# Five-slot probability ring in the attention phase, with context and row-sum matmuls issued in pairs and the dispatch staging buffers made smaller

A Trainium2 kernel in raw Bass for eight cores, reviewed for correctness before it was run.

## The reference

~~~python
import numpy as np
import jax
import jax.numpy as jnp
def _softmax(x, axis=-1):
    return jax.nn.softmax(x, axis=axis)
def _gelu(x):
    return jax.nn.gelu(x, approximate=True)
def _silu(x):
    return jax.nn.silu(x)
def _sigmoid(x):
    return jax.nn.sigmoid(x)
def _layernorm(x, axis=-1, eps=1e-5):
    m = jnp.mean(x, axis=axis, keepdims=True)
    v = jnp.var(x, axis=axis, keepdims=True)
    return (x - m) / jnp.sqrt(v + eps)
def _scatter_add(tgt, idx, src, axis=0):
    return tgt.at[idx].add(src)
def _segment_sum(src, seg, n):
    return jax.ops.segment_sum(src, seg, n)
kernel_name = 'mk_prb_d1_jaxref_1024_d5c7aa'
def setup_inputs(seed: int = 0):
    np.random.seed(seed)
    _w = jnp.asarray
    def _L0_attn_setup():
        import jax, jax.numpy as jnp
        import numpy as np
        B, S, D_IN, D_OUT, H = (4, 2048, 1024, 1024, 16)
        HD = D_OUT // H
        key = jax.random.key(seed)
        ks = jax.random.split(key, 6)
        s = 1.0 / np.sqrt(D_IN)
        return {'x': jax.random.normal(ks[0], (B, S, D_IN), dtype=jnp.float32), 'Wq': jax.random.uniform(ks[1], (D_IN, D_OUT), jnp.float32, -s, s), 'Wk': jax.random.uniform(ks[2], (D_IN, D_OUT), jnp.float32, -s, s), 'Wv': jax.random.uniform(ks[3], (D_IN, D_OUT), jnp.float32, -s, s), 'Wo': jax.random.uniform(ks[4], (D_OUT, D_OUT), jnp.float32, -s, s), 'bo': jax.random.uniform(ks[5], (D_OUT,), jnp.float32, -s, s)}
    _L0_attn_in = _L0_attn_setup()
    def _L0_ffn_setup():
        import jax, jax.numpy as jnp
        import numpy as np
        H = 1024
        I = 512
        E = 8
        K = 2
        SI = I * 2
        B, S = (2, 1024)
        def _mlp(x, gw, uw, dw):
            return jax.nn.silu(x @ gw.T) * (x @ uw.T) @ dw.T
        key = jax.random.key(seed)
        ks = jax.random.split(key, 9)
        s = 0.02
        return {'x': jax.random.normal(ks[0], (B, S, H), jnp.float32), 'gate_w': jax.random.normal(ks[1], (E, H), jnp.float32) * s, 'lb_bias': jnp.zeros((E,), jnp.float32), 'expert_gate_w': jax.random.normal(ks[2], (E, I, H), jnp.float32) * s, 'expert_up_w': jax.random.normal(ks[3], (E, I, H), jnp.float32) * s, 'expert_down_w': jax.random.normal(ks[4], (E, H, I), jnp.float32) * s, 'shared_gate_w': jax.random.normal(ks[5], (SI, H), jnp.float32) * s, 'shared_up_w': jax.random.normal(ks[6], (SI, H), jnp.float32) * s, 'shared_down_w': jax.random.normal(ks[7], (H, SI), jnp.float32) * s}
    _L0_ffn_in = _L0_ffn_setup()
    _d = {
        "L0_attn_x": _L0_attn_in["x"],
        "L0_attn_Wq": _L0_attn_in["Wq"],
        "L0_attn_Wk": _L0_attn_in["Wk"],
        "L0_attn_Wv": _L0_attn_in["Wv"],
        "L0_attn_Wo": _L0_attn_in["Wo"],
        "L0_attn_bo": _L0_attn_in["bo"],
        "L0_ffn_gate_w": _L0_ffn_in["gate_w"],
        "L0_ffn_lb_bias": _L0_ffn_in["lb_bias"],
        "L0_ffn_expert_gate_w": _L0_ffn_in["expert_gate_w"],
        "L0_ffn_expert_up_w": _L0_ffn_in["expert_up_w"],
        "L0_ffn_expert_down_w": _L0_ffn_in["expert_down_w"],
        "L0_ffn_shared_gate_w": _L0_ffn_in["shared_gate_w"],
        "L0_ffn_shared_up_w": _L0_ffn_in["shared_up_w"],
        "L0_ffn_shared_down_w": _L0_ffn_in["shared_down_w"],
    }
    _x0 = _d["L0_attn_x"]
    _d["L0_attn_x"] = jax.random.normal(jax.random.fold_in(jax.random.key(seed), 1), (2, 8192, 1024), dtype=_x0.dtype)
    del _x0
    return _d
def reference(L0_attn_x, L0_attn_Wq, L0_attn_Wk, L0_attn_Wv, L0_attn_Wo, L0_attn_bo, L0_ffn_gate_w, L0_ffn_lb_bias, L0_ffn_expert_gate_w, L0_ffn_expert_up_w, L0_ffn_expert_down_w, L0_ffn_shared_gate_w, L0_ffn_shared_up_w, L0_ffn_shared_down_w):
    def _L0_attn_ref(x, Wq, Wk, Wv, Wo, bo):
        import jax, jax.numpy as jnp
        import numpy as np
        B, S, D_IN, D_OUT, H = (4, 2048, 1024, 1024, 16)
        HD = D_OUT // H
        b, n, _ = x.shape
        q = (x @ Wq).reshape(b, n, H, HD).transpose(0, 2, 1, 3)
        k = (x @ Wk).reshape(b, n, H, HD).transpose(0, 2, 1, 3)
        v = (x @ Wv).reshape(b, n, H, HD).transpose(0, 2, 1, 3)
        scores = jnp.einsum('bhqd,bhkd->bhqk', q, k) / np.sqrt(HD).astype(np.float32)
        causal = jnp.tril(jnp.ones((n, n), dtype=bool))
        scores = jnp.where(causal, scores, -jnp.inf)
        attn = jax.nn.softmax(scores, axis=-1)
        ctx = jnp.einsum('bhqk,bhkd->bhqd', attn, v)
        ctx = ctx.transpose(0, 2, 1, 3).reshape(b, n, D_OUT)
        return ctx @ Wo + bo
    def _L0_ffn_ref(x, gate_w, lb_bias, expert_gate_w, expert_up_w, expert_down_w, shared_gate_w, shared_up_w, shared_down_w):
        import jax, jax.numpy as jnp
        import numpy as np
        H = 1024
        I = 512
        E = 8
        K = 2
        SI = I * 2
        B, S = (2, 1024)
        def _mlp(x, gw, uw, dw):
            return jax.nn.silu(x @ gw.T) * (x @ uw.T) @ dw.T
        b, s, h = x.shape
        xf = x.reshape(-1, h)
        logits = xf @ gate_w.T + lb_bias
        scores = jax.nn.sigmoid(logits.astype(jnp.float32))
        topw, topi = jax.lax.top_k(scores, K)
        topw = (topw / (topw.sum(-1, keepdims=True) + 1e-08)).astype(x.dtype)
        out = jnp.zeros_like(xf)
        for e in range(E):
            m = topi == e
            sel = m.any(axis=-1)
            cnt = m.sum()
            wmean = (topw * m).sum() / jnp.maximum(cnt, 1).astype(topw.dtype)
            y = _mlp(xf, expert_gate_w[e], expert_up_w[e], expert_down_w[e])
            out = out + jnp.where(sel[:, None], y * wmean, jnp.zeros((), x.dtype))
        out = out.reshape(b, s, h)
        out = out + _mlp(x, shared_gate_w, shared_up_w, shared_down_w)
        return out
    x = L0_attn_x
    xn = _layernorm(x, axis=-1)
    x = x + _L0_attn_ref(xn, L0_attn_Wq, L0_attn_Wk, L0_attn_Wv, L0_attn_Wo, L0_attn_bo) + _L0_ffn_ref(xn, L0_ffn_gate_w, L0_ffn_lb_bias, L0_ffn_expert_gate_w, L0_ffn_expert_up_w, L0_ffn_expert_down_w, L0_ffn_shared_gate_w, L0_ffn_shared_up_w, L0_ffn_shared_down_w)
    return x
~~~

## The kernel before

This version passed the check below.

Parts that the change does not touch are left out, as marked.

~~~python
import numpy as np
import concourse.bass as bass
import concourse.bacc as bacc
import concourse.mybir as mybir
from concourse.bass_utils import run_bass_kernel_spmd
from contextlib import ExitStack
F32 = mybir.dt.float32
BF16 = mybir.dt.bfloat16
I32 = mybir.dt.int32
U32 = mybir.dt.uint32
AF = mybir.ActivationFunctionType
ALU = mybir.AluOpType
AX = mybir.AxisListType
D = 1024
NH = 16
HD = 64
NE = 8
IE = 512
EXP_SHIFT = 2.0
LN_EPS = 1e-5
def units_of(g):
    units = [[(kt, 0, 0)] for kt in range(16 * g)]
# ... lines 23 to 27 left out
class SelfCount:
    def __init__(self, eng, sem):
        self.eng = eng
        self.sem = sem
        self.n = 0
    def inc(self, ins):
        ins.then_inc(self.sem, 1)
        self.n += 1
    def settle(self):
        self.eng.wait_ge(self.sem, self.n)
def build_nc(S=8192):
    T = S // 4
    PFX = S
    NKT = PFX // 128
    NQT = T // 128
    NQB = T // 512
    NCH = S // 512
    NCHO = T // 512
    NT = 2 * S // 128
    NBLK = (2 * T - NE) // 256 + NE
    WE = 24 * IE
    UNITS = [units_of(g) for g in range(NQB)]
    NU = [len(u) for u in UNITS]
    NUH = sum(NU)
    NGRP = 8 * NQB
    nc = bacc.Bacc("TRN2", target_bir_lowering=False,
                   dynamic_dma_scratch_size=16384)
    x_b = nc.dram_tensor("x_b", [D, S], F32, kind="ExternalInput")
    x_o = nc.dram_tensor("x_o", [D, S], F32, kind="ExternalInput")
    x_own = nc.dram_tensor("x_own", [T, D], F32, kind="ExternalInput")
    wq = nc.dram_tensor("wq", [D, D], F32, kind="ExternalInput")
    wk = nc.dram_tensor("wk", [D, D], F32, kind="ExternalInput")
    wv = nc.dram_tensor("wv", [D, D], F32, kind="ExternalInput")
    wo = nc.dram_tensor("wo", [D, D], F32, kind="ExternalInput")
    bo = nc.dram_tensor("bo", [1, D], F32, kind="ExternalInput")
    gwT = nc.dram_tensor("gwT", [D, NE], F32, kind="ExternalInput")
    lb = nc.dram_tensor("lb", [1, NE], F32, kind="ExternalInput")
    wexp = nc.dram_tensor("wexp", [NE, 128, WE], F32, kind="ExternalInput")
    sgwT = nc.dram_tensor("sgwT", [D, 2 * IE], F32, kind="ExternalInput")
    suwT = nc.dram_tensor("suwT", [D, 2 * IE], F32, kind="ExternalInput")
    sdwT = nc.dram_tensor("sdwT", [2 * IE, D], F32, kind="ExternalInput")
    msk = nc.dram_tensor("msk", [128, 32], F32, kind="ExternalInput")
    y = nc.dram_tensor("y", [T, D], F32, kind="ExternalOutput")
    k_spill = nc.dram_tensor("k_spill", [8, 128, PFX], BF16, kind="Internal")
    v_spill = nc.dram_tensor("v_spill", [8, 128, NKT * 128], BF16, kind="Internal")
    wbf = nc.dram_tensor("wbf", [NE, 128, WE], BF16, kind="Internal")
    xs = nc.dram_tensor("xs", [NBLK * 256, D], BF16, kind="Internal")
    ys = nc.dram_tensor("ys", [NBLK * 256, D], F32, kind="Internal")
    xsT_d = nc.dram_tensor("xsT_d", [NBLK, 128, 8 * 256], BF16, kind="Internal")
    r_spill = nc.dram_tensor("r_spill", [T, D], F32, kind="Internal")
    es = ExitStack()
    def sb(st, name, shape, dtype):
        return st.enter_context(nc.sbuf_tensor(name, shape, dtype))
    def ps(st, name, shape, dtype=F32):
        return st.enter_context(nc.psum_tensor(name, shape, dtype))
    def sem(name):
        return es.enter_context(nc.semaphore(name))
# ... lines 85 to 106 left out
    QW = 8 * T + 8 * D
# ... lines 108 to 110 left out
    with ExitStack() as m:
# ... lines 112 to 142 left out
        tri = sb(m, "tri", [128, 128], BF16)
        biot = sb(m, "biot", [1, NBLK], F32)
        ebm = sb(m, "ebm", [1, NBLK * NE], F32)
        ebf = sb(m, "ebf", [1, NBLK], F32)
        mmo = sb(m, "mmo", [128, NQT * NE], BF16)
        nb8 = sb(m, "nb8", [128, NE], F32)
# ... lines 149 to 168 left out
        psM2 = ps(m, "psM2", [128, 512])
        psTt = ps(m, "psTt", [128, 512])
        psK = [ps(m, f"psK{i}", [128, 512]) for i in range(2)]
        psV = [ps(m, f"psV{i}", [128, 512]) for i in range(2)]
    cw = sb(es, "cw", [128, 8 * T + 8 * D], BF16)
    ctxT = cw[:, 0:8 * T]
    wo_sb = cw[:, 8 * T:8 * T + 8 * D]
    with ExitStack() as m:
        l_sb = sb(m, "l_sb", [128, 512], F32)
        rl_sb = sb(m, "rl_sb", [128, 512], F32)
        xf = [sb(m, f"xf{i}", [128, D], F32) for i in range(2)]
        kring, vring = [], []
        for i in range(2):
            kring.append(sb(m, f"kring{i}", [128, PFX], BF16))
            vring.append(sb(m, f"vring{i}", [128, PFX], BF16))
        xt = [wq_sb[:, (4 + i) * 1024:(5 + i) * 1024] for i in range(4)]
        xst = [wq_sb[:, (4 + 2 * i) * 1024:(6 + 2 * i) * 1024] for i in range(2)]
        pt = [wq_sb[:, i * 1024:(i + 1) * 1024] for i in range(4)]
        psO = [ps(m, f"psO{i}", [128, 512]) for i in range(2)]
        psL = [ps(m, f"psL{i}", [128, 512]) for i in range(2)]
        psS = [ps(m, f"psS{i}", [128, 1024]) for i in range(2)]
    with ExitStack() as m:
        wgu = [qw[:, i * 16 * IE:(i + 1) * 16 * IE] for i in range(2)]
        wdn = [qw[:, (32 + 8 * i) * IE:(40 + 8 * i) * IE] for i in range(2)]
        sgw = cw[:, 0:8 * 2 * IE]
        suw = cw[:, 8 * 2 * IE:16 * 2 * IE]
        sdw = cw[:, 16 * 2 * IE:16 * 2 * IE + 8 * D]
        xr = [sb(m, f"xr{i}", [128, D], F32) for i in range(3)]
        xsT = [sb(m, f"xsT{i}", [128, 8 * 256], BF16) for i in range(2)]
        sg_buf = [sb(m, f"sg{i}", [128, 512], BF16) for i in range(2)]
        h_sb = [sb(m, f"h{i}", [128, 4 * 256], BF16) for i in range(2)]
        ysb = [sb(m, f"ysb{i}", [128, D], F32) for i in range(4)]
        hs_sb = [sb(m, f"hs{i}", [128, 8 * 512], BF16) for i in range(2)]
# ... lines 202 to 237 left out
    s_rstd = sem("s_rstd")
    s_lg = sem("s_lg")
    s_sig = sem("s_sig")
    s_rt = sem("s_rt")
    s_ws = sem("s_ws")
    s_sc = sem("s_sc")
    s_wmean = sem("s_wmean")
    s_mm = sem("s_mm")
    s_disp = sem("s_disp")
    s_mmo = sem("s_mmo")
    s_cum = sem("s_cum")
    s_cumc = sem("s_cumc")
    s_idx = sem("s_idx")
    s_xf = [sem(f"s_xf{i}") for i in range(2)]
    s_xt = sem("s_xt")
    s_scat = [sem(f"s_scat{i}") for i in range(4)]
    s_zero = sem("s_zero")
    s_xst = [sem(f"s_xst{i}") for i in range(2)]
    s_xsd = [sem(f"s_xsd{i}") for i in range(2)]
    s_wbf = sem("s_wbf")
    s_ring = [sem(f"s_ring{i}") for i in range(2)]
    s_smm = sem("s_smm")
    s_exp = sem("s_exp")
    s_msk = sem("s_msk")
    s_pav = sem("s_pav")
    s_grp = sem("s_grp")
    s_lc = sem("s_lc")
    s_lb = sem("s_lb")
    s_rl = sem("s_rl")
    s_ctx = sem("s_ctx")
    s_xl = [sem(f"s_xl{i}") for i in range(3)]
    s_xst3 = [sem(f"s_xst3{i}") for i in range(3)]
    s_wo = sem("s_wo")
    s_bo = sem("s_bo")
# ... lines 272 to 293 left out
    def beside(b):
        return pieces[len(pieces) * b // NBLK:len(pieces) * (b + 1) // NBLK]
    gu_order = [("r", 0, 0), ("r", 0, 1)]
    d_order = []
    for b in range(NBLK):
        if b + 1 < NBLK:
            gu_order += [("r", b + 1, 0), ("r", b + 1, 1)]
        gu_order += [("s", tb, i) for kind, tb, i in beside(b) if kind == "gu"]
# ... lines 302 to 307 left out
    def unit0(q):
        return (q // NQB) * NUH + sum(NU[:q % NQB])
    def masked0(q, u):
        return 9 * q + u - (NU[q % NQB] - 9)
    def pool_program(g):
# ... lines 313 to 337 left out
        g.iota(iot[:, :], [[32, 4], [1, 10]], channel_multiplier=0,
               allow_small_or_imprecise_dtypes=True).then_inc(s_const, 1)
        g.iota(iop[:, :], [[1, 1]], channel_multiplier=1,
               allow_small_or_imprecise_dtypes=True).then_inc(s_const, 1)
        g.memset(eps_col[:, :], LN_EPS).then_inc(s_const, 1)
        g.wait_ge(s_const, 9)
# ... lines 344 to 356 left out
        g.iota(desc8[:, :], [[-1, NE]], base=NE, channel_multiplier=0,
               allow_small_or_imprecise_dtypes=True).then_inc(s_const, 1)
        g.iota(thr8[:, :], [[256, NE]], channel_multiplier=0,
               allow_small_or_imprecise_dtypes=True).then_inc(s_const, 1)
        g.iota(lt64[:, :], [[-1, NE], [1, NE]], channel_multiplier=0,
               allow_small_or_imprecise_dtypes=True).then_inc(s_const, 1)
        g.iota(iotj[:, :], [[1, 128]], channel_multiplier=0,
               allow_small_or_imprecise_dtypes=True).then_inc(s_const, 1)
        g.iota(biot[:, :], [[1, NBLK]], channel_multiplier=0,
               allow_small_or_imprecise_dtypes=True).then_inc(s_const, 1)
        g.wait_ge(s_const, 21)
        for row, half in ((0, 0), (32, 1), (64, 0), (96, 1)):
            g.memset(sel_f[row:row + 1, half * 64:half * 64 + 64], 1.0).then_inc(s_const, 1)
        g.wait_ge(s_const, 25)
        for ci in range(NCH):
# ... lines 372 to 380 left out
            if ci == NCH - 2:
                g.wait_ge(s_strip, 2 * NCH)
                load_w(wq_sb, wq, s_wq)
        g.wait_ge(s_vev, 8 * NCH)
        g.wait_ge(s_idx, 3)
        g.wait_ge(s_kst[0], 16 * NCH)
        g.wait_ge(s_kst[1], 16 * NCH)
        g.wait_ge(s_vst[0], 16 * NCH)
        g.wait_ge(s_vst[1], 16 * NCH)
        load_w(wo_sb, wo, s_wo)
        g.wait_ge(s_zero, 16 * NCH)
        def scatter(tt):
            g.wait_ge(s_xt, tt + 1)
            for idx in (idx1, idx2):
                g.indirect_dma_start(
                    out=xs[:, :], out_offset=bass.IndirectOffsetOnAxis(ap=idx[:, tt:tt + 1], axis=0),
                    in_=xt[tt % 4], in_offset=None).then_inc(s_scat[tt % 4], 16)
        def round_weights(half):
            at = half * 64 * WE
            g.dma_start(out=bass.AP(wbf, at, [[WE, 64], [2048, 6], [1, 2048]]),
                        in_=bass.AP(wexp, at, [[WE, 64], [2048, 6], [1, 2048]])
                        ).then_inc(s_wbf, 16)
        for q in range(NGRP):
            for u in range(NU[q % NQB] - 9, NU[q % NQB]):
                n = unit0(q) + u
                at = 8 * T + (n % 4) * 1024
                g.wait_ge(s_exp, n + 1)
                unit = UNITS[q % NQB][u]
                if len(unit) == 1:
                    own = bass.AP(qw, at, [[QW, 128], [512, 2], [1, 32]])
                    by = bass.AP(msk_sb, 0, [[32, 128], [0, 2], [1, 32]])
                else:
                    own = bass.AP(qw, at, [[QW, 128], [512, 2], [unit[1][2], 2], [1, 32]])
                    by = bass.AP(msk_sb, 0, [[32, 128], [0, 2], [0, 2], [1, 32]])
                g.tensor_tensor(own, own, by, ALU.mult).then_inc(s_msk, 1)
            if 2 <= q < NQT + 2:
                scatter(q - 2)
            if q < 2 * NE:
                round_weights(q)
        g.wait_ge(s_pav, 8 * NUH)
        g.wait_ge(s_ctx, NGRP)
        g.dma_start(out=bo_sb[:, :], in_=bo[:, :]).then_inc(s_bo, 16)
# ... lines 423 to 432 left out
        for i in range(4):
            g.wait_ge(s_yst[i], 16 * len(range(i, 2 * NBLK, 4)))
        for tt in range(NQT):
            if tt >= 2:
                g.wait_ge(s_c1, tt - 1)
                g.wait_ge(s_c2, tt - 1)
            for k, idx in enumerate((idx1, idx2)):
                g.indirect_dma_start(
                    out=gat[2 * (tt % 2) + k][:, :], out_offset=None, in_=ys[:, :],
                    in_offset=bass.IndirectOffsetOnAxis(ap=idx[:, tt:tt + 1], axis=0)
                    ).then_inc(s_gat[tt % 2], 16)
    def pe_program(t):
        def strips(idx):
            ci, other = idx // 2, idx % 2
            if other:
                src = xoth[ci % 2]
                t.wait_ge(s_xr[ci % 2], 16 * (ci // 2 + 1))
            else:
                src = xch[ci % 2]
                t.wait_ge(s_xb[ci % 2], 16 * (ci // 2 + 1))
            if idx:
                t.wait_ge(s_st, idx)
            for dc in range(8):
                at = 32 * (dc % 4)
                t.matmul(psSt[at:at + 32, :], stat_w[:, dc * 32:(dc + 1) * 32],
                         src[:, dc * 512:(dc + 1) * 512], start=(dc < 4), stop=False,
                         tile_position=(0, at), skip_group_check=True)
            for dc in range(8):
# ... lines 461 to 463 left out
                ins = t.matmul(psSt[at:at + 32, :], sq_w[:, :],
                               x2[dc // 4][:, (dc % 4) * 512:(dc % 4 + 1) * 512],
                               start=False, stop=(dc >= 4),
                               tile_position=(0, at), skip_group_check=True)
            ins.then_inc(s_strip, 1)
        def broadcast(ci):
            t.wait_ge(s_st, 2 * ci + 1)
# ... lines 471 to 473 left out
            t.matmul(psM2[:, :], sel_q[:, :], st_sb[:, :],
                     start=True, stop=True).then_inc(s_bc, 1)
        def by_token(idx):
            t.wait_ge(s_st, idx + 1)
            if idx:
                t.wait_ge(s_ttc, idx)
            for j in range(4):
                ins = t.matmul(psTt[:, 10 * j:10 * j + 10], st_sb[:, 128 * j:128 * j + 128],
                               sel10[:, :], start=True, stop=True)
            ins.then_inc(s_tt, 1)
        def k_block(ci, hp):
            n = ci * 8 + hp
            if n >= 2:
                t.wait_ge(s_kev, n - 1)
            for dc in range(8):
                ins = t.matmul(psK[n % 2][:, :],
                               wk_sb[:, dc * D + hp * 128: dc * D + hp * 128 + 128],
                               xnp[ci % 2][:, dc * 512:(dc + 1) * 512],
                               start=(dc == 0), stop=(dc == 7))
            ins.then_inc(s_kmm, 1)
        def v_block(ci, j):
            gi, jt = j // 4, j % 4
# ... lines 496 to 498 left out
            for dc in range(8):
                ins = t.matmul(psV[n % 2][:, :],
                               xnp[ci % 2][:, dc * 512 + jt * 128: dc * 512 + jt * 128 + 128],
                               wv_sb[:, dc * D + gi * 512: dc * D + gi * 512 + 512],
                               start=(dc == 0), stop=(dc == 7))
            ins.then_inc(s_vmm, 1)
        t.wait_ge(s_const, 11)
        t.wait_ge(s_sel, 16)
# ... lines 507 to 514 left out
        t.matmul(psV[0][:, 0:NE], ones_row_f[:, :], lb_sb[:, :],
                 start=True, stop=True).then_inc(s_cs, 1)
        t.wait_ge(s_wk, 32)
        t.wait_ge(s_csb, 2)
# ... lines 519 to 536 left out
        def dispatch_counts():
            t.wait_ge(s_ws, 2)
            t.matmul(psM2[0:1, 0:16], ones_col_f[:, :], wsum[:, :],
                     start=True, stop=True).then_inc(s_sc, 1)
            t.wait_ge(s_mmo, 1)
            t.matmul(psTt[:, 0:NQT * NE], tri[:, :], mmo[:, :], start=True, stop=True)
            t.matmul(psM1[:, 0:NQT * NE], ones_mat[:, :], mmo[:, :],
                     start=True, stop=True).then_inc(s_cum, 1)
        t.wait_ge(s_wq, 32)
        t.wait_ge(s_own, NCH)
# ... lines 547 to 549 left out
        for n in range(8 * NCHO):
            hp, tc = n // NCHO, n % NCHO
            t.wait_ge(s_kev, NCH * 8 + n - 1)
            for dc in range(8):
                ins = t.matmul(
                    psK[n % 2][:, :],
                    wq_sb[:, dc * D + hp * 128: dc * D + hp * 128 + 128],
                    xn_own[:, dc * T + tc * 512: dc * T + tc * 512 + 512],
                    start=(dc == 0), stop=(dc == 7))
            ins.then_inc(s_kmm, 1)
            if n == 5 * NCHO:
                dispatch_counts()
        t.wait_ge(s_kev, NCH * 8 + 8 * NCHO)
        t.wait_ge(s_vev, 8 * NCH)
        def scores(q, u):
            g, rb = q % NQB, (q // NQB) % 2
            n = unit0(q) + u
            qcol = (q // NQB) * T + g * 512
            if n >= 2:
                t.wait_ge(s_exp, n - 1)
            for kt, q0, c0 in UNITS[g][u]:
                for h in range(2):
                    ins = t.matmul(
                        psS[n % 2][:, h * 512 + c0: h * 512 + c0 + 512 - q0],
                        kring[rb][h * 64:h * 64 + 64, kt * 128:kt * 128 + 128],
                        q_sb[h * 64:h * 64 + 64, qcol + q0: qcol + 512],
                        start=True, stop=True, tile_position=(64 * h, 0))
            ins.then_inc(s_smm, 1)
        def context(q, u):
            g, rb = q % NQB, (q // NQB) % 2
            n = unit0(q) + u
            t.wait_ge(s_exp, n + 1)
            if n == 0:
                t.wait_ge(s_cumc, 2)
                t.wait_ge(s_wmean, 1)
            if u >= NU[g] - 9:
                t.wait_ge(s_msk, masked0(q, u) + 1)
            if u == 0 and q >= 2:
                t.wait_ge(s_ctx, q - 1)
            for kt, q0, c0 in UNITS[g][u]:
                for h in range(2):
                    t.matmul(psO[q % 2][h * 64:h * 64 + 64, q0:512],
                             vring[rb][:, kt * 128 + h * 64: kt * 128 + h * 64 + 64],
                             pt[n % 4][:, h * 512 + c0: h * 512 + c0 + 512 - q0],
                             start=(u == 0), stop=False, tile_position=(0, 64 * h),
                             skip_group_check=True)
        def row_sums(q, u, strip):
            g = q % NQB
            n = unit0(q) + u
            for kt, q0, c0 in UNITS[g][u]:
                for h in range(2):
                    at = 32 * (strip + h)
                    ins = t.matmul(psL[q % 2][at:at + 32, q0:512], ones_blk[:, :],
                                   pt[n % 4][:, h * 512 + c0: h * 512 + c0 + 512 - q0],
                                   start=(u == strip // 2), stop=False, tile_position=(0, at),
                                   skip_group_check=True)
            return ins
        def close(q):
            g = q % NQB
            rows = 64 if g == 0 else 128
            t.wait_ge(s_lc, q + 1)
            t.matmul(psL[q % 2][:, :], sel_f[0:rows, :], l_sb[0:rows, :],
                     start=True, stop=True, skip_group_check=True).then_inc(s_lb, 1)
        order = [(q, u) for q in range(NGRP) for u in range(NU[q % NQB])]
        for n in range(len(order) + 2):
            if n < len(order):
                q, u = order[n]
                if u == 0 and q % NQB == 0:
                    hp = q // NQB
                    t.wait_ge(s_ring[hp % 2], 32 * (hp // 2 + 1))
                scores(q, u)
            if n >= 2:
                q, u = order[n - 2]
                full = NU[q % NQB] - 9
                context(q, u)
                if u >= full:
                    ins = row_sums(q, u, 0)
                    ins.then_inc(s_pav, 1)
                elif u % 2 == 1:
                    row_sums(q, u - 1, 0).then_inc(s_pav, 1)
                    row_sums(q, u, 2).then_inc(s_pav, 1)
                if u == NU[q % NQB] - 1:
                    t.drain().then_inc(s_grp, 1)
                if q >= 1 and u == 4:
                    close(q - 1)
        close(NGRP - 1)
        t.wait_ge(s_ctx, NGRP)
        t.wait_ge(s_wo, 32)
        for tt in range(NQT):
            for hc in range(2):
                n = tt * 2 + hc
                if n >= 2:
                    t.wait_ge(s_r, n - 1)
                for dc in range(8):
                    t.matmul(psY[hc][:, :],
                             ctxT[:, dc * T + tt * 128: dc * T + tt * 128 + 128],
                             wo_sb[:, dc * D + hc * 512: dc * D + hc * 512 + 512],
                             start=(dc == 0), stop=False)
                if n == 0:
                    t.wait_ge(s_bo, 16)
                t.matmul(psY[hc][:, :], ones_row_bf[:, :],
                         bo_sb[:, hc * 512: hc * 512 + 512], start=False,
                         stop=True).then_inc(s_o, 1)
        t.wait_ge(s_wmean, 4)
        t.matmul(psWM[:, :], ones_row_f[:, :], wmean_row[:, :],
                 start=True, stop=True).then_inc(s_wmb, 1)
        def gate_up(b):
            w = b % 2
            t.wait_ge(s_wgu[w], 16 * (b // 2 + 1))
            t.wait_ge(s_xsT[w], 16 * (b // 2 + 1))
            for pair in range(2):
                n = gu_at[("r", b, pair)]
                if n >= 2:
                    t.wait_ge(s_silu, n - 1)
                    t.wait_ge(s_h, n - 1)
                for dst, at in ((psGx[n % 2], 0), (psUx[n % 2], 8 * IE)):
                    for half in range(2):
                        ic = 2 * pair + half
                        for dc in range(8):
                            col = at + dc * IE + ic * 128
                            ins = t.matmul(dst[:, half * 256:half * 256 + 256],
                                           wgu[w][:, col:col + 128],
                                           xsT[w][:, dc * 256:(dc + 1) * 256],
                                           start=(dc == 0), stop=(dc == 7))
                ins.then_inc(s_gu, 1)
        def down_free(d, hc):
            if d == 0:
                t.wait_ge(s_r, 2 * NQT)
            elif d_order[d - 1][0] == "r":
                before = sum(1 for item in d_order[:d] if item[0] == "r")
                if hc == 0:
                    t.wait_ge(s_ya, before)
                else:
                    t.wait_ge(s_yv, before)
            else:
                before = sum(1 for item in d_order[:d] if item[0] == "s")
                t.wait_ge(s_shd, 2 * (before - 1) + hc + 1)
        def down(b):
# ... lines 688 to 690 left out
            for j in range(2):
                for hc in range(2):
                    down_free(d_at[("r", b, j)], hc)
                    for ic in range(4):
                        ins = t.matmul(psD[hc][:, :],
                                       h_sb[w][:, ic * 256 + j * 128: ic * 256 + j * 128 + 128],
                                       wdn[w][:, ic * D + hc * 512: ic * D + hc * 512 + 512],
                                       start=(ic == 0), stop=(ic == 3))
                    ins.then_inc(s_d, 1)
        def shared_gate_up(tb, ic):
            n = gu_at[("s", tb, ic)]
            t.wait_ge(s_silu, n - 1)
            t.wait_ge(s_h, n - 1)
            for dst, w in ((psGx[n % 2], sgw), (psUx[n % 2], suw)):
                for dc in range(8):
                    ins = t.matmul(dst[:, :],
                                   w[:, dc * 2 * IE + ic * 128: dc * 2 * IE + ic * 128 + 128],
                                   xn_own[:, dc * T + tb * 512: dc * T + tb * 512 + 512],
                                   start=(dc == 0), stop=(dc == 7))
            ins.then_inc(s_gu, 1)
        def shared_down(tb, j):
            t.wait_ge(s_h, gu_at[("s", tb, 7)] + 1)
            for hc in range(2):
                down_free(d_at[("s", tb, j)], hc)
                for ic in range(8):
                    ins = t.matmul(psD[hc][:, :],
                                   hs_sb[tb % 2][:, ic * 512 + j * 128: ic * 512 + j * 128 + 128],
                                   sdw[:, ic * D + hc * 512: ic * D + hc * 512 + 512],
                                   start=(ic == 0), stop=(ic == 7))
                ins.then_inc(s_d, 1)
        gate_up(0)
        t.wait_ge(s_shw, 48)
# ... lines 723 to 737 left out
    def act_program(a):
# ... lines 739 to 815 left out
                v_copy(ci, j)
            if ci == NCH - 2:
                a.wait_ge(s_rvar, 1)
                a.activation(tvar[:, :], tvar[:, :], AF.Sqrt,
                             bias=eps_col[:, :]).then_inc(s_rstd, 1)
        for n in range(8 * NCHO):
            hp, tc = n // NCHO, n % NCHO
            a.wait_ge(s_kmm, NCH * 8 + n + 1)
            a.copy(q_sb[:, hp * T + tc * 512: hp * T + tc * 512 + 512],
                   psK[n % 2][:, :]).then_inc(s_kev, 1)
        for q in range(NGRP):
            for u, unit in enumerate(UNITS[q % NQB]):
                n = unit0(q) + u
                wide = 512 - unit[0][1] if len(unit) == 1 else 512
                a.wait_ge(s_smm, n + 1)
                if n >= 4:
                    a.wait_ge(s_pav, n - 3)
                a.activation(bass.AP(qw, 8 * T + (n % 4) * 1024, [[QW, 128], [512, 2], [1, wide]]),
                             bass.AP(psS[n % 2], 0, [[1024, 128], [512, 2], [1, wide]]),
                             AF.Exp, scale=0.125, bias=-EXP_SHIFT).then_inc(s_exp, 1)
        def silu(n):
            gb = n % 2
            a.wait_ge(s_gu, n + 1)
            if n >= 2:
                a.wait_ge(s_h, n - 1)
            a.activation(sg_buf[gb][:, :], psGx[gb][:, :], AF.Silu).then_inc(s_silu, 1)
        def left_half(b, j):
            n = 2 * b + j
            a.wait_ge(s_d, 2 * d_at[("r", b, j)] + 1)
            if n >= 4:
                a.wait_ge(s_yst[n % 4], 16 * (n // 4))
            a.copy(ysb[n % 4][:, 0:512], psD[0][:, :]).then_inc(s_ya, 1)
        silu(0)
        silu(1)
        for b in range(NBLK):
            if b + 1 < NBLK:
                silu(gu_at[("r", b + 1, 0)])
                silu(gu_at[("r", b + 1, 1)])
# ... lines 854 to 857 left out
            left_half(b, 1)
        for n in range(gu_at[("s", NCHO // 2, 0)], len(gu_order)):
            silu(n)
    def dve_program(v):
# ... lines 862 to 864 left out
        v.wait_ge(s_const, 11)
        st.inc(v.tensor_scalar(iot[:, :], iot[:, :], iop[:, :], None, ALU.is_equal))
        st.settle()
        st.inc(v.tensor_tensor(iot[:, 0:20], iot[:, 0:20], iot[:, 20:40], ALU.add))
# ... lines 869 to 1018 left out
        dp.settle()
        dp.inc(v.tensor_scalar(off8[:, :], cum8[:, :], 256.0, None, ALU.mult))
        dp.inc(v.tensor_tensor(nb8[:, :], nb8[:, :], cum8[:, :], ALU.add))
        dp.settle()
# ... lines 1023 to 1025 left out
        dp.inc(v.tensor_tensor(ebm.ap().rearrange("p (b e) -> p b e", e=NE),
                               bass.AP(biot, 0, [[NBLK, 1], [1, NBLK], [0, NE]]),
                               bass.AP(nb8, 0, [[NE, 1], [0, NBLK], [1, NE]]), ALU.is_ge))
        dp.settle()
        dp.inc(v.tensor_tensor(tot, m1o[:, :], pos, ALU.mult))
# ... lines 1031 to 1043 left out
        v.wait_ge(s_wmean, 1)
        v.tensor_scalar(sc_row[:, 8:16], sc_row[:, 8:16], 1.0, None,
                        ALU.max).then_inc(s_wmean, 1)
        v.wait_ge(s_wmean, 2)
# ... lines 1048 to 1051 left out
        for q in range(NGRP):
            hp, g = q // NQB, q % NQB
            rows = 64 if g == 0 else 128
            v.wait_ge(s_grp, q + 1)
            if q:
                v.wait_ge(s_lb, q)
            v.tensor_copy(l_sb[0:rows, :], psL[q % 2][0:rows, :]).then_inc(s_lc, 1)
            v.wait_ge(s_lb, q + 1)
            if q:
                v.wait_ge(s_ctx, q)
            v.reciprocal(rl_sb[:, :], psL[q % 2][:, :]).then_inc(s_rl, 1)
            v.wait_ge(s_rl, q + 1)
            v.tensor_tensor(ctxT[:, hp * T + g * 512: hp * T + g * 512 + 512],
                            psO[q % 2][:, :], rl_sb[:, :], ALU.mult).then_inc(s_ctx, 1)
            if 1 <= q <= NQT:
                tt = q - 1
                v.wait_ge(s_xf[tt % 2], 16 * (tt // 2 + 1))
                v.wait_ge(s_mm, 256)
                if tt >= 4:
                    v.wait_ge(s_scat[tt % 4], 32 * (tt // 4))
                v.tensor_scalar(xt[tt % 4], xf[tt % 2][:, :], rs_o[:, tt:tt + 1],
                                nm_o[:, tt:tt + 1], ALU.mult, ALU.add).then_inc(s_xt, 1)
        for n in range(NQT * 2):
            tt, hc = n // 2, n % 2
            if hc == 0:
                v.wait_ge(s_xl[tt % 3], 16 * (tt // 3 + 1))
            v.wait_ge(s_o, n + 1)
            half = xr[tt % 3][:, hc * 512:hc * 512 + 512]
            v.tensor_tensor(half, psY[hc][:, :], half, ALU.add).then_inc(s_r, 1)
        v.wait_ge(s_wmb, 1)
        tokens = ctmp.ap().rearrange("p (t e) -> p t e", e=NE)
        for k, (mask, coef) in enumerate(((m1o, coef1), (m2o, coef2))):
            if k:
                v.wait_ge(s_coef, 2)
            v.tensor_tensor(tokens, mask.ap().rearrange("p (t e) -> p t e", e=NE),
                            bass.AP(psWM, 0, [[NE, 128], [0, NQT], [1, NE]]),
# ... lines 1088 to 1094 left out
        def expert_hidden(b):
            for pair in range(2):
                if b >= 2 and pair == 0:
                    v.wait_ge(s_d, 2 * d_at[("r", b - 2, 1)] + 2)
                hidden(gu_at[("r", b, pair)], h_sb[b % 2][:, pair * 512:pair * 512 + 512])
# ... lines 1100 to 1105 left out
        def shared_hidden(tb, ic):
            if tb >= 2 and ic == 0:
                v.wait_ge(s_d, 2 * d_at[("s", tb - 2, 3)] + 2)
            hidden(gu_at[("s", tb, ic)], hs_sb[tb % 2][:, ic * 512:(ic + 1) * 512])
# ... lines 1110 to 1117 left out
        expert_hidden(0)
        for b in range(NBLK):
            if b + 1 < NBLK:
                expert_hidden(b + 1)
            for kind, tb, i in beside(b):
# ... lines 1123 to 1128 left out
        HT = NQT // 2
# ... lines 1130 to 1153 left out
    def sp_program(sy):
# ... lines 1155 to 1174 left out
        for j in range(4):
            for mask, dst in ((x2[0], m1o), (x2[1], m2o)):
                sy.dma_start(out=dst[32 * j:32 * j + 32, :].rearrange("p (t e) -> p t e", e=NE),
                             in_=bass.AP(mask, j * NE, [[2048, 32], [8 * NE, NQT], [1, NE]])
                             ).then_inc(s_mm, 16)
            for stat, dst in ((rs_t, rs_o), (nm_t, nm_o)):
                sy.dma_start(out=dst[32 * j:32 * j + 32, :],
                             in_=stat[0:32, j * NQT:(j + 1) * NQT]).then_inc(s_mm, 16)
# ... lines 1183 to 1187 left out
        def load_pair(hp):
            rb = hp % 2
            if hp >= 2:
                sy.wait_ge(s_pav, NUH * (hp - 1))
            sy.dma_start(out=kring[rb][:, :],
                         in_=bass.AP(k_spill, hp * 128 * PFX, [[PFX, 128], [1, PFX]])
# ... lines 1194 to 1197 left out
        load_pair(0)
        sy.wait_ge(s_mm, 256)
        for tt in range(2):
            sy.dma_start(out=xf[tt][:, :], in_=x_own[tt * 128:(tt + 1) * 128, :]
                         ).then_inc(s_xf[tt], 16)
        sy.wait_ge(s_sc, 1)
        sy.wait_ge(s_idx, 3)
        sy.wait_ge(s_wmean, 1)
        load_pair(1)
        for tt in range(2, NQT):
            sy.wait_ge(s_xt, tt - 1)
            sy.dma_start(out=xf[tt % 2][:, :], in_=x_own[tt * 128:(tt + 1) * 128, :]
                         ).then_inc(s_xf[tt % 2], 16)
            if tt % NQB == NQB - 1:
                load_pair(tt // NQB + 2)
        for i in range(4):
            sy.wait_ge(s_scat[i], 32 * NQT // 4)
        for b in range(NBLK + 1):
            if b < NBLK:
                if b >= 2:
                    sy.wait_ge(s_xsd[b % 2], 16 * (b // 2))
                sy.dma_start(out=xst[b % 2].rearrange("p (c t) -> p c t", c=8),
                             in_=xs[b * 256:(b + 1) * 256, :], transpose=True
                             ).then_inc(s_xst[b % 2], 16)
            if b:
                sy.wait_ge(s_xst[(b - 1) % 2], 16 * ((b - 1) // 2 + 1))
                sy.dma_start(out=bass.AP(xsT_d, (b - 1) * 128 * 2048, [[2048, 128], [1, 2048]]),
                             in_=xst[(b - 1) % 2]).then_inc(s_xsd[(b - 1) % 2], 16)
            if b == NBLK // 4:
                load_pair(6)
            if b == 5 * NBLK // 8:
                load_pair(7)
        sy.wait_ge(s_pav, 8 * NUH)
        sy.wait_ge(s_ctx, NGRP)
        def tile_from(k):
            i = k % 3
            if k >= 3:
                sy.wait_ge(s_xst3[i], 16 * (k // 3))
            if k < NQT:
                src = x_own[k * 128:(k + 1) * 128, :]
            else:
                if k < NQT + HT:
                    tt, last = k - NQT, k - NQT
                else:
                    tt = k - NQT - HT
                    last = NQT + tt if tt < HT else tt
                sy.wait_ge(s_xst3[last % 3], 16 * (last // 3 + 1))
                src = r_spill[tt * 128:(tt + 1) * 128, :]
            sy.dma_start(out=xr[i][:, :], in_=src).then_inc(s_xl[i], 16)
        HT = NQT // 2
        for k in range(3):
            tile_from(k)
        sy.wait_ge(s_wbf, 16 * 2 * NE)
        for i in range(2):
            sy.wait_ge(s_xsd[i], 16 * len(range(i, NBLK, 2)))
        sp_g = sy.alloc_register("sp_g")
        sp_d = sy.alloc_register("sp_d")
        def load_gate_up(b):
            w = b % 2
            sy.reg_load(sp_g, ebi[0:1, b:b + 1])
            if b >= 2:
                sy.wait_ge(s_gu, gu_at[("r", b - 2, 1)] + 1)
            sy.dma_start(out=wgu[w], in_=bass.AP(wbf, sp_g, [[WE, 128], [1, 16 * IE]])
                         ).then_inc(s_wgu[w], 16)
            sy.dma_start(out=xsT[w][:, :],
                         in_=bass.AP(xsT_d, b * 128 * 2048, [[2048, 128], [1, 2048]])
                         ).then_inc(s_xsT[w], 16)
        def load_down(b):
            w = b % 2
            sy.reg_load(sp_d, ebi[0:1, b:b + 1])
# ... lines 1268 to 1286 left out
        def store_outputs(b):
            for n in (2 * b, 2 * b + 1):
                sy.wait_ge(s_ya, n + 1)
                sy.wait_ge(s_yv, n + 1)
                sy.dma_start(out=ys[n * 128:(n + 1) * 128, :], in_=ysb[n % 4][:, :]
                             ).then_inc(s_yst[n % 4], 16)
        for b in range(NBLK):
            if 1 <= b and b + 1 < NBLK:
                load_gate_up(b + 1)
            if b + 1 < NBLK:
                load_down(b + 1)
            for kind, tb, i in beside(b):
# ... lines 1299 to 1311 left out
        for i in range(3):
            sy.wait_ge(s_xst3[i], 16 * len(range(i, 2 * NQT + HT, 3)))
    with es, nc.Block() as block:
        @block.tensor
# ... lines 1316 to 1333 left out
def make_in_maps(inputs):
    x = np.asarray(inputs["L0_attn_x"], np.float32)
    B, S, _ = x.shape
# ... lines 1337 to 1372 left out
def kernel(**inputs):
    x = np.asarray(inputs["L0_attn_x"])
    B, S, _ = x.shape
# ... lines 1376 to 1383 left out
~~~

## The change

The attention loop now runs further ahead. Exponentiated scores go into a ring of five slots instead of four, and the tensor engine issues scores every trip, two context units on odd trips and two row-sum units on even trips, so that matmuls of one tiling stay together. Masked units now alternate between the two row-sum strip pairs as the full units do. The fifth slot is paid for by cutting the token staging ring from four tiles to three and the transpose staging from two tiles to one.

~~~diff
--- before.py
+++ after.py
@@ -180,11 +180,11 @@
         kring, vring = [], []
         for i in range(2):
             kring.append(sb(m, f"kring{i}", [128, PFX], BF16))
             vring.append(sb(m, f"vring{i}", [128, PFX], BF16))
-        xt = [wq_sb[:, (4 + i) * 1024:(5 + i) * 1024] for i in range(4)]
-        xst = [wq_sb[:, (4 + 2 * i) * 1024:(6 + 2 * i) * 1024] for i in range(2)]
-        pt = [wq_sb[:, i * 1024:(i + 1) * 1024] for i in range(4)]
+        xt = [wq_sb[:, (5 + i) * 1024:(6 + i) * 1024] for i in range(3)]
+        xst = wq_sb[:, 5 * 1024:7 * 1024]
+        pt = [wq_sb[:, i * 1024:(i + 1) * 1024] for i in range(5)]
         psO = [ps(m, f"psO{i}", [128, 512]) for i in range(2)]
         psL = [ps(m, f"psL{i}", [128, 512]) for i in range(2)]
         psS = [ps(m, f"psS{i}", [128, 1024]) for i in range(2)]
     with ExitStack() as m:
@@ -249,12 +249,12 @@
     s_cumc = sem("s_cumc")
     s_idx = sem("s_idx")
     s_xf = [sem(f"s_xf{i}") for i in range(2)]
     s_xt = sem("s_xt")
-    s_scat = [sem(f"s_scat{i}") for i in range(4)]
+    s_scat = [sem(f"s_scat{i}") for i in range(3)]
     s_zero = sem("s_zero")
-    s_xst = [sem(f"s_xst{i}") for i in range(2)]
-    s_xsd = [sem(f"s_xsd{i}") for i in range(2)]
+    s_xst = sem("s_xst")
+    s_xsd = sem("s_xsd")
     s_wbf = sem("s_wbf")
     s_ring = [sem(f"s_ring{i}") for i in range(2)]
     s_smm = sem("s_smm")
     s_exp = sem("s_exp")
@@ -393,18 +393,18 @@
             g.wait_ge(s_xt, tt + 1)
             for idx in (idx1, idx2):
                 g.indirect_dma_start(
                     out=xs[:, :], out_offset=bass.IndirectOffsetOnAxis(ap=idx[:, tt:tt + 1], axis=0),
-                    in_=xt[tt % 4], in_offset=None).then_inc(s_scat[tt % 4], 16)
+                    in_=xt[tt % 3], in_offset=None).then_inc(s_scat[tt % 3], 16)
         def round_weights(half):
             at = half * 64 * WE
             g.dma_start(out=bass.AP(wbf, at, [[WE, 64], [2048, 6], [1, 2048]]),
                         in_=bass.AP(wexp, at, [[WE, 64], [2048, 6], [1, 2048]])
                         ).then_inc(s_wbf, 16)
         for q in range(NGRP):
             for u in range(NU[q % NQB] - 9, NU[q % NQB]):
                 n = unit0(q) + u
-                at = 8 * T + (n % 4) * 1024
+                at = 8 * T + (n % 5) * 1024
                 g.wait_ge(s_exp, n + 1)
                 unit = UNITS[q % NQB][u]
                 if len(unit) == 1:
                     own = bass.AP(qw, at, [[QW, 128], [512, 2], [1, 32]])
@@ -589,9 +589,9 @@
             for kt, q0, c0 in UNITS[g][u]:
                 for h in range(2):
                     t.matmul(psO[q % 2][h * 64:h * 64 + 64, q0:512],
                              vring[rb][:, kt * 128 + h * 64: kt * 128 + h * 64 + 64],
-                             pt[n % 4][:, h * 512 + c0: h * 512 + c0 + 512 - q0],
+                             pt[n % 5][:, h * 512 + c0: h * 512 + c0 + 512 - q0],
                              start=(u == 0), stop=False, tile_position=(0, 64 * h),
                              skip_group_check=True)
         def row_sums(q, u, strip):
             g = q % NQB
@@ -599,9 +599,9 @@
             for kt, q0, c0 in UNITS[g][u]:
                 for h in range(2):
                     at = 32 * (strip + h)
                     ins = t.matmul(psL[q % 2][at:at + 32, q0:512], ones_blk[:, :],
-                                   pt[n % 4][:, h * 512 + c0: h * 512 + c0 + 512 - q0],
+                                   pt[n % 5][:, h * 512 + c0: h * 512 + c0 + 512 - q0],
                                    start=(u == strip // 2), stop=False, tile_position=(0, at),
                                    skip_group_check=True)
             return ins
         def close(q):
@@ -610,29 +610,28 @@
             t.wait_ge(s_lc, q + 1)
             t.matmul(psL[q % 2][:, :], sel_f[0:rows, :], l_sb[0:rows, :],
                      start=True, stop=True, skip_group_check=True).then_inc(s_lb, 1)
         order = [(q, u) for q in range(NGRP) for u in range(NU[q % NQB])]
-        for n in range(len(order) + 2):
+        for n in range(len(order) + 5):
             if n < len(order):
                 q, u = order[n]
                 if u == 0 and q % NQB == 0:
                     hp = q // NQB
                     t.wait_ge(s_ring[hp % 2], 32 * (hp // 2 + 1))
                 scores(q, u)
-            if n >= 2:
-                q, u = order[n - 2]
-                full = NU[q % NQB] - 9
-                context(q, u)
-                if u >= full:
-                    ins = row_sums(q, u, 0)
-                    ins.then_inc(s_pav, 1)
-                elif u % 2 == 1:
-                    row_sums(q, u - 1, 0).then_inc(s_pav, 1)
-                    row_sums(q, u, 2).then_inc(s_pav, 1)
-                if u == NU[q % NQB] - 1:
-                    t.drain().then_inc(s_grp, 1)
-                if q >= 1 and u == 4:
-                    close(q - 1)
+            if n % 2 == 1:
+                for m in (n - 3, n - 2):
+                    if 0 <= m < len(order):
+                        context(*order[m])
+            else:
+                for m in (n - 4, n - 3):
+                    if 0 <= m < len(order):
+                        q, u = order[m]
+                        row_sums(q, u, 2 * (u % 2) if q % NQB else 0).then_inc(s_pav, 1)
+                        if u == NU[q % NQB] - 1:
+                            t.drain().then_inc(s_grp, 1)
+                        if q >= 1 and u == 4:
+                            close(q - 1)
         close(NGRP - 1)
         t.wait_ge(s_ctx, NGRP)
         t.wait_ge(s_wo, 32)
         for tt in range(NQT):
@@ -827,11 +826,11 @@
             for u, unit in enumerate(UNITS[q % NQB]):
                 n = unit0(q) + u
                 wide = 512 - unit[0][1] if len(unit) == 1 else 512
                 a.wait_ge(s_smm, n + 1)
-                if n >= 4:
-                    a.wait_ge(s_pav, n - 3)
-                a.activation(bass.AP(qw, 8 * T + (n % 4) * 1024, [[QW, 128], [512, 2], [1, wide]]),
+                if n >= 5:
+                    a.wait_ge(s_pav, n - 4)
+                a.activation(bass.AP(qw, 8 * T + (n % 5) * 1024, [[QW, 128], [512, 2], [1, wide]]),
                              bass.AP(psS[n % 2], 0, [[1024, 128], [512, 2], [1, wide]]),
                              AF.Exp, scale=0.125, bias=-EXP_SHIFT).then_inc(s_exp, 1)
         def silu(n):
             gb = n % 2
@@ -1066,11 +1065,11 @@
             if 1 <= q <= NQT:
                 tt = q - 1
                 v.wait_ge(s_xf[tt % 2], 16 * (tt // 2 + 1))
                 v.wait_ge(s_mm, 256)
-                if tt >= 4:
-                    v.wait_ge(s_scat[tt % 4], 32 * (tt // 4))
-                v.tensor_scalar(xt[tt % 4], xf[tt % 2][:, :], rs_o[:, tt:tt + 1],
+                if tt >= 3:
+                    v.wait_ge(s_scat[tt % 3], 32 * (tt // 3))
+                v.tensor_scalar(xt[tt % 3], xf[tt % 2][:, :], rs_o[:, tt:tt + 1],
                                 nm_o[:, tt:tt + 1], ALU.mult, ALU.add).then_inc(s_xt, 1)
         for n in range(NQT * 2):
             tt, hc = n // 2, n % 2
             if hc == 0:
@@ -1209,21 +1208,18 @@
             sy.dma_start(out=xf[tt % 2][:, :], in_=x_own[tt * 128:(tt + 1) * 128, :]
                          ).then_inc(s_xf[tt % 2], 16)
             if tt % NQB == NQB - 1:
                 load_pair(tt // NQB + 2)
-        for i in range(4):
-            sy.wait_ge(s_scat[i], 32 * NQT // 4)
-        for b in range(NBLK + 1):
-            if b < NBLK:
-                if b >= 2:
-                    sy.wait_ge(s_xsd[b % 2], 16 * (b // 2))
-                sy.dma_start(out=xst[b % 2].rearrange("p (c t) -> p c t", c=8),
-                             in_=xs[b * 256:(b + 1) * 256, :], transpose=True
-                             ).then_inc(s_xst[b % 2], 16)
+        for i in range(3):
+            sy.wait_ge(s_scat[i], 32 * len(range(i, NQT, 3)))
+        for b in range(NBLK):
             if b:
-                sy.wait_ge(s_xst[(b - 1) % 2], 16 * ((b - 1) // 2 + 1))
-                sy.dma_start(out=bass.AP(xsT_d, (b - 1) * 128 * 2048, [[2048, 128], [1, 2048]]),
-                             in_=xst[(b - 1) % 2]).then_inc(s_xsd[(b - 1) % 2], 16)
+                sy.wait_ge(s_xsd, 16 * b)
+            sy.dma_start(out=xst.rearrange("p (c t) -> p c t", c=8),
+                         in_=xs[b * 256:(b + 1) * 256, :], transpose=True).then_inc(s_xst, 16)
+            sy.wait_ge(s_xst, 16 * (b + 1))
+            sy.dma_start(out=bass.AP(xsT_d, b * 128 * 2048, [[2048, 128], [1, 2048]]),
+                         in_=xst).then_inc(s_xsd, 16)
             if b == NBLK // 4:
                 load_pair(6)
             if b == 5 * NBLK // 8:
                 load_pair(7)
@@ -1247,10 +1243,9 @@
         HT = NQT // 2
         for k in range(3):
             tile_from(k)
         sy.wait_ge(s_wbf, 16 * 2 * NE)
-        for i in range(2):
-            sy.wait_ge(s_xsd[i], 16 * len(range(i, NBLK, 2)))
+        sy.wait_ge(s_xsd, 16 * NBLK)
         sp_g = sy.alloc_register("sp_g")
         sp_d = sy.alloc_register("sp_d")
         def load_gate_up(b):
             w = b % 2
~~~

## The check

The check is the build for the chip, then a run in the instruction-level simulator with its race detector on. The run must end, and the outputs must be finite and agree with the reference within bounds. The ways it can end:

A. it passes
B. a data race: two accesses to the same memory (SBUF, PSUM or DRAM) that nothing orders, a PSUM bank conflict among them
C. a semaphore race: a wait that different increments can meet, or an increment or clear that is not ordered with a wait and can change what the wait sees
D. deadlock or hang: instructions wait on each other for ever, whether the build finds the cycle, the simulator stops, or the run times out
E. NaN or inf turns up in an output or on the way
F. wrong values: finite, but they differ from the reference by more than the check allows
G. a read of memory that was never written or still holds another tile's data, or an access out of bounds
H. the build refuses the kernel: no space, an operand or instruction that the hardware rules do not allow, or a check of the builder such as low-precision accumulation
I. the chip stops the program with an error

## The review, before the run

With S=8192: T=2048, NQT=16, NQB=4, NGRP=32 and NBLK=23. NU is 9, 25, 41, 57, so NUH=132 and there are 1056 units.

**Space in `wq_sb` (8192 columns).** `pt` takes 0..5119, `xt` takes 5120..8191 and `xst` takes 5120..7167. `pt` is disjoint from both others. `xst` overlaps only `xt[0]` and `xt[1]`. The exp and mask offsets both use `(n % 5) * 1024`, and both matmul readers use `pt[n % 5]`.

**Loop coverage.** Trip n=3 runs contexts 0 and 1, and trip n=4 runs row sums 0 and 1. Contexts 1054 and 1055 fall at n=1057, and their row sums at n=1058. `len(order) + 5` covers both. Each unit increments `s_pav` once, in unit order, so `8 * NUH` is reached exactly.

**`pt` reuse.** Exp n waits `s_pav` >= n-4, so row sums through n-5 are done. Context n-5 came earlier on the same in-order engine and had waited for the mask. The slot is free.

**Deadlock between PE and ACT.** Exp n needs row sums n-5, issued by trip n-1 at the latest. Trips up to n-1 need exps only up to n-3, through `scores` (`s_exp` >= n-1) and the newest context, n-2 of its own trip. There is no cycle.

**Pairs across group boundaries.** NU is odd, so a pair can hold the last unit of q and the first of q+1. Context (q+1, 0) waits `s_ctx` >= q, which needs `close(q - 1)`, issued after row sums of (q, 4). By then row sums have reached at least two units before the start of q+1. The shortest group has 9 units, so that is (q, 7) or later. That same wait frees `psO` and `psL` of parity q+1 before the later row sums start there. The drain still follows all contexts and row sums of its group.

**Row-sum strips.** For g>0, `2 * (u % 2)` gives strip 0 at u=0 and strip 2 at u=1. `start=(u == strip // 2)` fires on both, and both are full-width units because at least 16 full units come first. The strips lie in separate 32-partition quadrants, which the PSUM page of the Trainium skill treats as independent for the written bits. For g=0 only strip 0 is used, which matches `rows = 64`. `sel_f` adds rows 0 and 64, and rows 32 and 96, so masked units on strip 2 are still counted.

**First use of PSUM.** Context 0 still carries the `s_cumc` and `s_wmean` waits and precedes every row sum. The extra early `scores(3)` touches `psS[1]`, which `scores(1)` already wrote.

**`xt` ring.** The DVE waits `s_scat[tt % 3]` >= 32*(tt//3), exactly the earlier scatters of that slot at two DMAs of 16 each. Scatter tt-3 sits in Pool group tt-1. The DVE reaches this wait only after `s_ctx` of group tt+1, whose masks Pool issues later still. There is no cycle. The final SP waits are 192, 160 and 160, for 6, 5 and 5 tiles.

**`xst`.** The transpose waits `s_xsd` >= 16*b and the store waits `s_xst` >= 16*(b+1). One DMA is in flight on each semaphore. `s_xsd` >= 16*23 precedes the weight loads that reuse `qw`. `load_pair(6)` at b=5 and `load_pair(7)` at b=14 stay inside `range(NBLK)`.

**K/V ring.** `load_pair` waits `s_pav` >= NUH*(hp-1), which still means every context of pair hp-2 is done. When scores of a new pair wait for `s_ring`, row sums trail by only a few units, so the load is already free to run.

**Numerics.** Operands and dtypes are unchanged; only the order of the fp32 row-sum additions differs.

The place that deserves least trust is the group-boundary pairing with `close`, followed by any use of `wq_sb` or the renamed semaphores in lines not shown. The shown lines close the first.

A 0.87, B 0.04, C 0.01, D 0.04, E 0.005, F 0.02, G 0.005, H 0.01, I 0.00

Forecast: A

## The result

The version passed the check. It also gave the right result on a Trainium2 chip.

## Which parts matter

Each of these was run through the same check:

- the change without its part at lines 184 to 256 (from `xt = [wq_sb[:, (4 + i) * 1024:(5 + i) * 1024] for i in range(4)]`) of the kernel before: was refused by the build ("IndexError: list index out of range /   line 1310, in build_nc: @block.tensor /   line 1312, in _: pe_program(t)")
- the change without its part at lines 614 to 634 (from `for n in range(len(order) + 2):`) of the kernel before: passed the check
- the change without its part at lines 1213 to 1252 (from `for i in range(4):`) of the kernel before: was refused by the build ("IndexError: list index out of range /   line 1375, in kernel: nc = build_nc(S) /   line 1326, in build_nc: @block.sync")

## Why

The version holds because every reuse still waits on the last reader, and no engine waits on work that comes later in its own program. Slips marked "not run" come from reading the code.

**Probability ring.** Exp n writes slot `n % 5` after `a.wait_ge(s_pav, n - 4)`, so row sums through n-5 are done. Context n-5 came earlier on PE and had itself waited on `s_exp` and, for masked units, `s_msk`. One unit less in that wait (`n - 5`) would no longer cover the row sums of n-5; exp n would then rest on `a.wait_ge(s_smm, n + 1)`, which is met by scores that PE issues after those row sums (not run).

**PE against ACT.** Context pair (2k, 2k+1) is issued at trip 2k+3 and its row sums at trip 2k+4. Row sums n-5 therefore come at trip n-1 at the latest. Everything on PE through that trip needs only exps through n-3, so exp n waits on nothing that waits on exp n.

**Loop end.** There are 1056 units. Contexts 1054 and 1055 fall at trip 1057 and their row sums at 1058, inside `range(len(order) + 5)`. Had the bound stayed at `+ 2`, trip 1058 and the last `t.drain().then_inc(s_grp, 1)` would be missing. PE would then stop in `close(NGRP - 1)` on `s_lc`, while DVE waited on `s_grp` (not run).

**Group boundaries.** NU is odd, so one pair can hold the last unit of q and the first of q+1. In code order, context (q+1, 0) with its `s_ctx` wait then stands before row sums (q, last). That wait needs `close(q - 1)`, which is issued after row sums (q, 4). Row sums have by then reached (q, NU-2), which is (q, 7) in the shortest group, so the close stands earlier. Issuing the close at u == 8 would put it behind the wait in a nine-unit group that starts at an even unit, and PE would wait for its own later instruction (not run).

**Row-sum strips.** `2 * (u % 2) if q % NQB else 0` starts strip 0 at u = 0 and strip 2 at u = 1, in different 32-partition quadrants. For g = 0 `close` reads only 64 rows, and the `else 0` keeps all sums there. Without it the odd units of those groups would be left out of the denominator (not run).

**Staging.** `pt` ends at column 5119, and `xt` and `xst` begin at 5120. `xst` overlaps `xt[0]` and `xt[1]`, and the SP waits on `s_scat` for 192, 160 and 160 stand before the first transpose. With one `xst` tile, `sy.wait_ge(s_xsd, 16 * b)` and `sy.wait_ge(s_xst, 16 * (b + 1))` keep a single DMA in flight on each semaphore, and each wait is for its full count.

**Runs with a part left out.** With the old PE loop kept and the rest of the change in place, the check passed. The five-slot ring and the smaller staging therefore do not depend on the new issue order. The other two runs were refused with "list index out of range". The code accounts for that: `pt[n % 5]` against four slots in one, and `s_scat[i]` over `range(4)` against three semaphores in the other. They show that those parts must change together and say nothing about ordering.

**Not settled.** The new loop over a four-slot ring was not run. No times are shown, so whether the pairing gains anything is open.

## On a chip

A simulator pass leaves real timing open: the Trainium skill's "PSUM — Partial Sum Buffer" page says the hardware does not arbitrate a bank collision but reports an error, and colliding accesses can lose or corrupt data. Here the result on a Trainium2 chip was also right, as reported above. Speed, and repeated runs under other timings, are not shown.

## The review in hindsight

The forecast was right. The deciding step was counting the lag between contexts and row sums and then testing it at the group boundary: "The shortest group has 9 units, so that is (q, 7) or later", set against a close issued at u = 4. That is where the new order could have made PE wait on itself.

The ring argument, with row sums n-5 issued by trip n-1, was also counted out correctly. The run that kept the old loop bears out that the ring and the staging stand without the new order.

There is one loose spot. The deadlock paragraph gives "`scores` (`s_exp` >= n-1)" for trips up to n-1, but that is the wait of `scores` at trip n. At trip n-1 the wait is for n-2. The conclusion drawn, exps only up to n-3, is the correct one.

## What to carry to other kernels

When the depth of a ring changes, carry it to every user: list lookups, flat address arithmetic, wait counts and the final drains. Two of the three runs with a part left out were refused because a list lookup no longer matched; an address such as `8 * T + (n % 5) * 1024` makes no such lookup and has to be read. When matmuls are regrouped across loop trips, write down the trip at which each unit's stages are issued, then check every wait at a group boundary against the instruction that releases it. Where a staging buffer shrinks to one tile, check that each refill waits for the DMA that empties the tile, and either keep one DMA in flight per semaphore and wait for its full count, or wait for the total of those in flight: the Trainium skill's "DMA: Bandwidth & Descriptors" page warns that two DMAs in flight on one semaphore can fill each other's count.
